# A change to a kernel

A Trainium2 kernel in Tile for eight cores. Each change is traced through the code before it is run; then its result is given, and at the end why.

## The inputs

From the reference program:

~~~python
kernel_name = 'mk_conv_attn_hybrid_d2_conv_nhwc1024_r4_ac42e3'
~~~

The reference program's inputs, by name, type and shape, before any split over the cores:

~~~text
x: bfloat16 [16, 16, 16, 256]
L0_conv_t: bfloat16 [16]
L0_conv_weights1: bfloat16 [16, 16, 16, 2]
L0_conv_ke_weights: bfloat16 [4, 8, 32]
L0_conv_ke_bias: bfloat16 [1, 1, 32]
L1_attn_W_q: bfloat16 [256, 256]
L1_attn_W_k: bfloat16 [256, 256]
L1_attn_W_v: bfloat16 [256, 256]
L1_attn_W_o: bfloat16 [256, 256]
L1_ffn_router_w: bfloat16 [256, 8]
L1_ffn_w_fc: bfloat16 [8, 256, 1024]
L1_ffn_w_proj: bfloat16 [8, 1024, 256]
~~~

## The kernel

This version passes the check below.

~~~python
import math
import ml_dtypes
import numpy as np
import concourse.bass as bass
import concourse.tile as tile
from concourse import mybir
from concourse.replica_groups import (
    PhysicalAddress,
    get_dma_mask_from_physical,
    logical_to_physical_core_id,
)
W = 96
FILL = {}
F32 = mybir.dt.float32
BF16 = mybir.dt.bfloat16
ALU = mybir.AluOpType
AF = mybir.ActivationFunctionType
AX = mybir.AxisListType
NEG = -1.0e30
class _WarmPE:
    def __init__(self, nc):
        self.nc, self.n, self.zero, self.spare = nc, 0, None, None
    def fill(self):
        cols = FILL.get(self.n, 0) if self.spare is not None else 0
        while cols > 0:
            c = min(cols, 128)
            self.nc.tensor.matmul(self.spare[:, 0:c], self.zero[:, 0:128], self.zero[:, 0:c], start=True, stop=True)
            cols -= c
        self.n += 1
    def matmul(self, *args, **kw):
        self.fill()
        return self.nc.tensor.matmul(*args, **kw)
    def transpose(self, *args, **kw):
        self.fill()
        return self.nc.tensor.transpose(*args, **kw)
def input_shard_spec():
    return {"x": (("core_a", "core_b", "hbm"), None, None, None)}
def _consts():
    P = 128
    l = np.arange(256)
    m = np.arange(16)
    ang = 2 * np.pi * np.outer(l, m) / 256.0
    F = np.concatenate([np.cos(ang), -np.sin(ang)], axis=1)
    sc = np.where(m == 0, 1.0, 2.0) / 256.0
    Gr = (np.cos(ang) * sc).T
    Gi = (-np.sin(ang) * sc).T
    Gi[0] = 0.0
    G = np.concatenate([Gr, Gi], axis=0)
    q = np.arange(P)
    cmask = np.concatenate([np.zeros((P, P)), np.where(q[None, :] <= q[:, None], 0.0, NEG)], axis=1)
    tri = (q[:, None] < q[None, :]).astype(np.float64)
    Fp = F.reshape(2, P, 32).transpose(1, 0, 2).reshape(P, 64)
    Gz = np.zeros((P, 4, 256))
    for g in range(4):
        Gz[32 * g:32 * g + 32, g] = G
    GT = np.tile(G.reshape(32, 2, P).transpose(2, 1, 0), (1, 1, 4)).reshape(P, 256)
    gb = (q[:, None] // 32 == np.arange(4)[None, :])
    Gz = Gz.reshape(P, 1024)
    io = np.tile(np.arange(1, W + 1)[None, :], (P, 1))
    ca = np.concatenate([np.eye(P), Fp], axis=1).astype(ml_dtypes.bfloat16)
    cb = np.concatenate([Gz, cmask, tri, np.ones((P, P)), GT, io], axis=1).astype(ml_dtypes.bfloat16)
    gm = (q[:, None] // 8 == q[None, :] // 8) / 8.0
    half = 16
    fr = np.exp(np.float32(-math.log(10000.0)) * np.arange(half, dtype=np.float32) / np.float32(half)).astype(np.float32)
    ct = np.zeros((32, 3))
    ct[:, 0] = np.concatenate([fr, fr])
    ct[:, 1] = np.concatenate([np.zeros(16), np.full(16, 0.25)])
    ct[:, 2] = np.concatenate([np.zeros(16), np.full(16, np.pi / 2)])
    em = np.zeros((P, 16))
    k = np.arange(32)
    em[:32] = (k[:, None] // 8 == np.arange(16)[None, :] % 4)
    tm = ((q[:, None] // 16) % 4 == np.arange(4)[None, :])
    e8 = np.tile(np.arange(8)[None, :], (P, 1))
    cf = np.concatenate([gm, em, tm, e8, gb], axis=1).astype(np.float32)
    return ca, cb, cf, ct.astype(np.float32)
def kernel(tc, ins, outs):
    nc = tc.nc
    P = 128
    can, cbn, cfn, ctn = _consts()
    ca_d = nc.inline_tensor(can, name="cst_a")
    cb_d = nc.inline_tensor(cbn, name="cst_b")
    cf_d = nc.inline_tensor(cfn, name="cst_f")
    ct_d = nc.inline_tensor(ctn, name="cst_t")
    out = outs[0]
    PE = mybir.EngineType.PE
    from contextlib import ExitStack, nullcontext
    with ExitStack() as st:
        cp = st.enter_context(tc.sbuf_pool(name="cp", bufs=1))
        wp = st.enter_context(tc.sbuf_pool(name="wp", bufs=1))
        sp = st.enter_context(tc.sbuf_pool(name="sp", bufs=2))
        s3 = st.enter_context(tc.sbuf_pool(name="s3", bufs=3))
        ps = st.enter_context(tc.psum_pool(name="ps", bufs=2))
        pz = st.enter_context(tc.psum_pool(name="pz", bufs=1))
        pe = _WarmPE(nc)
        def psum(tag, shape, dt, name):
            return (ps if tag in "abh" else pz).tile(shape, dt, name=name, tag=tag)
        x = []
        xv = ins["x"].rearrange("b t i c -> (b t i) c").rearrange("(n p) c -> p n c", p=P)
        def load(eng, shape, dt, src, name, pool=cp):
            t = pool.tile(shape, dt, name=name)
            eng.dma_start(out=t[:], in_=src)
            return t
        xa = load(nc.sync, [P, 2, 2, 256], BF16, xv.rearrange("p (b n) c -> p b n c", b=2), "xa")
        x = [xa[:, 0], xa[:, 1]]
        ca = load(nc.sync, [P, can.shape[1]], BF16, ca_d[:, :], "ca")
        tb = load(nc.sync, [32, 16], BF16, ins["L0_conv_t"][:].partition_broadcast(32), "tb")
        ct = load(nc.sync, [32, 3], F32, ct_d[:, :], "ct")
        w8 = cp.tile([P, 16, 16, 2], BF16, name="w8")
        nc.sync.dma_start(out=w8[:].rearrange("p o x r -> p (o x r)"),
                          in_=ins["L0_conv_weights1"].rearrange("i o x r -> i (o x r)").partition_broadcast(8))
        cf = load(nc.sync, [P, cfn.shape[1]], F32, cf_d[:, :], "cf")
        keb = load(nc.sync, [32, 32], BF16, ins["L0_conv_ke_weights"].rearrange("h c m -> (h c) m"), "keb")
        kbb = load(nc.sync, [P, 32], BF16,
                   ins["L0_conv_ke_bias"].rearrange("a b m -> (a b m)").partition_broadcast(P), "kbb")
        Wqk = {}
        for nm in ("o", "q", "k", "v"):
            Wqk[nm] = load(nc.gpsimd, [P, 2, 256], BF16, ins["L1_attn_W_" + nm].rearrange("(k p) d -> p k d", p=P), "W" + nm)
        Rb = load(nc.sync, [P, 2, 8], BF16, ins["L1_ffn_router_w"].rearrange("(k p) e -> p k e", p=P), "Rb")
        cb = load(nc.sync, [P, cbn.shape[1]], BF16, cb_d[:, :], "cb")
        wfa = wp.tile([P, 8, 2, 1024], BF16, name="wfa")
        wpa = wp.tile([P, 8, 8, 256], BF16, name="wpa")
        for e in range(8):
            nc.sync.dma_start(out=wfa[:, e], in_=ins["L1_ffn_w_fc"][e].rearrange("(k p) f -> p k f", p=P))
            nc.sync.dma_start(out=wpa[:, e], in_=ins["L1_ffn_w_proj"][e].rearrange("(k p) d -> p k d", p=P))
        wfc = [wfa[:, e] for e in range(8)]
        wpj = [wpa[:, e] for e in range(8)]
        ident = ca[:, 0:128]
        Fm = ca[:, 128:192].rearrange("p (k m) -> p k m", k=2)
        Gz = cb[:, 0:1024].rearrange("p (g l) -> p g l", g=4)
        cmask = cb[:, 1024:1280]
        tri = cb[:, 1280:1408]
        ones = cb[:, 1408:1536]
        GT = cb[:, 1536:1792].rearrange("p (k m) -> p k m", k=2)
        iota1 = cb[:, 1792:1792 + W]
        gm = cf[:, 0:128]
        em = cf[0:32, 128:144]
        tm = cf[:, 144:148]
        e8 = cf[:, 148:156]
        gb = cf[:, 156:160]
        freq, ph4, phs = ct[:, 0:1], ct[:, 1:2], ct[:, 2:3]
        wz = cp.tile([P, 256], BF16, name="wz")
        mh = cp.tile([P, 4], F32, name="mh")
        E = cp.tile([32, 16], F32, name="E")
        wt = cp.tile([P, 2, 16, 2], F32, name="wt")
        WBD = cp.tile([P, 32, 4, 16], BF16, name="WBD")
        WBA = cp.tile([P, 16, 4, 16], BF16, name="WBA")
        ab8 = cp.tile([P, 16, 16], BF16, name="ab8")
        awb = cp.tile([P, 2, 16], BF16, name="awb")
        rn = cp.tile([P, 16, 2], F32, name="rn")
        def timestep():
            v = nc.vector
            a_ = cp.tile([32, 16], F32, name="a_")
            u_ = cp.tile([32, 16], F32, name="u_")
            r_ = cp.tile([32, 16], F32, name="r_")
            v.tensor_scalar(a_[:], tb[:], freq, None, ALU.mult)
            yield
            v.tensor_scalar(u_[:], a_[:], 1.0 / (2 * math.pi), ph4, ALU.mult, ALU.add)
            yield
            MAGIC = 12582912.0
            v.tensor_scalar(u_[:], u_[:], MAGIC, None, ALU.add)
            yield
            v.tensor_scalar(u_[:], u_[:], MAGIC, None, ALU.subtract)
            yield
            C1 = 6.28125
            C2 = float(np.float32(np.round((2 * math.pi - C1) * 2**21) / 2**21))
            C3 = 2 * math.pi - C1 - C2
            src = a_
            for c in (C1, C2, C3):
                v.scalar_tensor_tensor(r_[:], u_[:], -c, src[:], ALU.mult, ALU.add)
                src = r_
                yield
            v.tensor_scalar(r_[:], r_[:], phs, 3.1415925, ALU.add, ALU.min)
            yield
            v.tensor_scalar(r_[:], r_[:], -3.1415925, None, ALU.max)
            nc.scalar.activation(E[:], r_[:], AF.Sin)
        kef = cp.tile([32, 32], F32, name="kef")
        def conv_weights():
            Em = cp.tile([32, 16, 16], F32, name="Em")
            nc.vector.tensor_tensor(Em[:], E[:].unsqueeze(2).to_broadcast([32, 16, 16]),
                                    em.unsqueeze(1).to_broadcast([32, 16, 16]), ALU.mult)
            pt = psum("h", [P, 2, 32], F32, "pt")
            for h in range(2):
                pe.matmul(pt[:, h, :], Em[:].rearrange("k t i -> k (t i)")[:, h * 128:(h + 1) * 128], kef[:],
                                 start=True, stop=True)
            return pt
        def conv_weights2(pt):
            nc.vector.tensor_tensor(wt[:].rearrange("p h x r -> p h (x r)"), pt[:],
                                    kbb[:].unsqueeze(1).to_broadcast([P, 2, 32]), ALU.add)
        w8r = w8[:].rearrange("p o x r -> p (x r) o")
        def expand(t):
            if t == 1:
                nc.scalar.activation(WBD[:, :, t, :], w8r, AF.Copy, scale=tm[:, t:t + 1])
            else:
                nc.vector.tensor_scalar(WBD[:, :, t, :], w8r, tm[:, t:t + 1], None, ALU.mult)
        a8 = cp.tile([P, 16, 16], F32, name="a8")
        sq8 = cp.tile([P, 16, 16, 2], F32, name="sq8")
        def abs_weights():
            nc.scalar.activation(sq8[:], w8[:], AF.Square)
        def abs_weights2():
            nc.gpsimd.tensor_tensor(a8[:], sq8[:, :, :, 0], sq8[:, :, :, 1], ALU.add)
        def expand_abs():
            for t in range(4):
                nc.vector.tensor_scalar(WBA[:, :, t, :], ab8[:], tm[:, t:t + 1], None, ALU.mult)
        def conv_norm():
            sq = cp.tile([P, 2, 16, 2], F32, name="sq")
            nc.vector.tensor_tensor(sq[:], wt[:], wt[:], ALU.mult)
            aw = cp.tile([P, 2, 16], F32, name="aw")
            nc.vector.tensor_tensor(aw[:], sq[:, :, :, 0], sq[:, :, :, 1], ALU.add)
            nc.scalar.activation(awb[:], aw[:], AF.Sqrt)
            nc.scalar.preload_act_table(AF.Exp)
        def conv_norm2():
            pn = psum("h", [P, 16, 2], F32, "pn")
            for xx in range(16):
                for g in range(2):
                    r = slice(64 * g, 64 * g + 64)
                    pe.matmul(pn[r, xx, :], WBA[r, xx].rearrange("p t o -> p (t o)"), awb[r, :, xx],
                                     start=True, stop=True)
            nc.vector.tensor_scalar(rn[:], pn[:], 1e-12, 1.0, ALU.add, ALU.max)
            nc.vector.reciprocal(rn[:], rn[:])
        WoT = cp.tile([P, 2, 256], BF16, name="WoT")
        A = cp.tile([P, 2, 256], BF16, name="A")
        B = cp.tile([P, 2, 264], BF16, name="B")
        Rc = cp.tile([P, 2, 8], F32, name="Rc")
        Rhl = cp.tile([P, 2, 16], BF16, name="Rhl")
        GRhl = cp.tile([P, 4, 16], BF16, name="GRhl")
        Rf = cp.tile([P, 2, 8], F32, name="Rf")
        def router_a():
            pR = psum("h", [P, 8], F32, "pR")
            for k in range(2):
                pe.matmul(pR[:], ones, Rb[:, k, :], start=(k == 0), stop=(k == 1))
            return pR
        def router_b(pR):
            for k in range(2):
                nc.vector.scalar_tensor_tensor(Rc[:, k, :], pR[:], -1.0 / 256, Rf[:, k, :], ALU.mult, ALU.add)
            nc.vector.tensor_copy(Rhl[:, :, 0:8], Rc[:])
            nc.vector.tensor_tensor(Rhl[:, :, 8:16], Rc[:], Rhl[:, :, 0:8], ALU.subtract)
        def router_c():
            pGR = psum("h", [P, 8], F32, "pGR")
            i = 0
            for h in range(2):
                for k in range(2):
                    pe.matmul(pGR[:], GT[:, k, :], Rhl[:, k, 8 * h:8 * h + 8], start=(i == 0), stop=(i == 3))
                    i += 1
            pWR = psum("b", [P, 2, 16], F32, "pWR")
            for ek in range(2):
                for dk in range(2):
                    pe.matmul(pWR[:, ek, :], Wqk["o"][:, dk, ek * 128:(ek + 1) * 128], Rhl[:, dk, :],
                                     start=(dk == 0), stop=(dk == 1))
            return pGR, pWR
        WR = cp.tile([P, 2, 8], F32, name="WR")
        GR = cp.tile([P, 4, 8], F32, name="GR")
        wrh = cp.tile([P, 2, 8], F32, name="wrh")
        WRhl = cp.tile([P, 2, 2, 8], BF16, name="WRhl")
        def router_d(pGR, pWR):
            nc.vector.tensor_copy(wrh[:], pWR[:, :, 0:8])
            gbb = gb.unsqueeze(2).to_broadcast([P, 4, 8])
            nc.vector.tensor_tensor(GR[:], pGR[:].unsqueeze(1).to_broadcast([P, 4, 8]), gbb, ALU.mult)
            nc.vector.tensor_tensor(WR[:], pWR[:, :, 8:16], wrh[:], ALU.add)
            nc.vector.tensor_copy(GRhl[:, :, 0:8], GR[:])
            nc.vector.tensor_tensor(GRhl[:, :, 8:16], GR[:], GRhl[:, :, 0:8], ALU.subtract)
            nc.vector.tensor_copy(WRhl[:, 0], WR[:])
            nc.vector.tensor_tensor(WRhl[:, 1], WR[:], WRhl[:, 0], ALU.subtract)
        def router_e():
            pBR = psum("h", [P, 2, 8], F32, "pBR")
            for dk in range(2):
                i = 0
                for h in range(2):
                    for ek in range(2):
                        pe.matmul(pBR[:, dk, :], Wqk["v"][:, ek, dk * 128:(dk + 1) * 128], WRhl[:, h, ek, :],
                                         start=(i == 0), stop=(i == 3))
                        i += 1
            nc.vector.tensor_copy(B[:, :, 256:264], pBR[:])
        def weight_products0():
            pw = psum("h", [P, 2, 256], BF16, "pw")
            for ek in range(2):
                for dk in range(2):
                    pe.transpose(pw[:, dk, ek * 128:(ek + 1) * 128], Wqk["o"][:, ek, dk * 128:(dk + 1) * 128], ident)
            nc.scalar.copy(WoT[:], pw[:])
        def weight_products1():
            pA = psum("h", [P, 2, 256], F32, "pA")
            for dk in range(2):
                for ek in range(2):
                    pe.matmul(pA[:, dk, :], Wqk["q"][:, ek, dk * 128:(dk + 1) * 128], Wqk["k"][:, ek, :],
                                     start=(ek == 0), stop=(ek == 1))
            nc.scalar.activation(A[:], pA[:], AF.Copy, scale=1.0 / 16)
        def weight_products2():
            pB = psum("h", [P, 2, 256], F32, "pB")
            for dk in range(2):
                for ek in range(2):
                    pe.matmul(pB[:, dk, :], Wqk["v"][:, ek, dk * 128:(dk + 1) * 128], WoT[:, ek, :],
                                     start=(ek == 0), stop=(ek == 1))
            nc.scalar.copy(B[:, :, 0:256], pB[:])
        xT = cp.tile([P, 2, 2, 256], BF16, name="xT")
        def conv_px():
            pxs = []
            for b in range(2):
                px = psum("ab"[b], [P, 2, 256], BF16, "px")
                for k in range(2):
                    for n in range(2):
                        pe.transpose(px[:, k, n * 128:(n + 1) * 128], x[b][:, n, k * 128:(k + 1) * 128], ident)
                pxs.append(px)
            return pxs
        def conv_front(pxs, fill):
            gst = cp.tile([P, 2, 2, 2], F32, name="gst")
            bs = cp.tile([P, 2, 2, 6], F32, name="bs")
            for b in range(2):
                for k in range(2):
                    nc.vector.bn_stats(bs[:, b, k, :], pxs[b][:, k, :])
                nc.scalar.copy(xT[:, b], pxs[b][:])
            for b in range(2):
                for k in range(2):
                    nc.vector.bn_aggr(gst[:, b, k, :], bs[:, b, k, :])
                    fill()
            gs4 = gst[:].rearrange("p b k s -> p (b k) s")
            g2 = cp.tile([P, 4], F32, name="g2")
            nc.vector.tensor_tensor(g2[:], gs4[:, :, 0], gs4[:, :, 0], ALU.mult)
            fill()
            nc.vector.tensor_tensor(gs4[:, :, 1], gs4[:, :, 1], g2[:], ALU.add)
            for _ in range(5):
                fill()
            return gs4
        def conv_pg(gs4):
            pg = psum("g", [P, 4, 2], F32, "pg")
            pe.matmul(pg[:].rearrange("p a b -> p (a b)"), gm, gs4.rearrange("p a b -> p (a b)"),
                             start=True, stop=True)
            return pg
        def conv_front2(pg, fill):
            gs = cp.tile([P, 4, 2], F32, name="gs")
            nc.vector.tensor_copy(gs[:], pg[:])
            gv = cp.tile([P, 4], F32, name="gv")
            nc.vector.tensor_tensor(gv[:], gs[:, :, 0], gs[:, :, 0], ALU.mult)
            nc.vector.scalar_tensor_tensor(gv[:], gs[:, :, 1], 1e-5, gv[:], ALU.add, ALU.subtract)
            grs = cp.tile([P, 4], F32, name="grs")
            nc.gpsimd.tensor_tensor(grs[:], gv[:], mh[:], ALU.pow)
            nm = cp.tile([P, 2, 4], BF16, name="nm")
            nc.vector.tensor_scalar(nm[:, 0, :], gs[:, :, 0], -1.0, None, ALU.mult)
            nc.vector.scalar_tensor_tensor(nm[:, 1, :], gs[:, :, 0], -1.0, nm[:, 0, :], ALU.mult, ALU.subtract)
            fill()
            Fs = cp.tile([P, 2, 2, 32], BF16, name="Fs")
            for b in range(2):
                nc.vector.tensor_tensor(Fs[:, b], Fm, grs[:, 2 * b:2 * b + 2].unsqueeze(2).to_broadcast([P, 2, 32]),
                                        ALU.mult)
            return nm, Fs
        def conv_mid(nm, Fs):
            pf = psum("g", [P, 2, 2, 2, 16], F32, "pf")
            for b in range(2):
                first = True
                for j in range(2):
                    for k in range(2):
                        pe.matmul(pf[:, b].rearrange("p n r x -> p n (r x)"),
                                         nm[:, j, 2 * b + k:2 * b + k + 1].to_broadcast([P, P]),
                                         Fs[:, b, k, :].unsqueeze(1).to_broadcast([P, 2, 32]),
                                         start=(first and b == 0), stop=False, skip_group_check=True)
                        first = False
                for n in range(2):
                    for k in range(2):
                        pe.matmul(pf[:, b, n].rearrange("p r x -> p (r x)"), xT[:, b, k, n * 128:(n + 1) * 128],
                                         Fs[:, b, k, :], start=False, stop=(k == 1), skip_group_check=True)
            return pf
        Z = cp.tile([P, 16, 3, 2, 2], BF16, name="Z")
        def conv_mid2(pf):
            t1 = cp.tile([P, 2, 2, 2, 16], F32, name="t1")
            t2 = cp.tile([P, 2, 2, 2, 16], F32, name="t2")
            wre = wt[:, :, :, 0].unsqueeze(2).to_broadcast([P, 2, 2, 16])
            wim = wt[:, :, :, 1].unsqueeze(2).to_broadcast([P, 2, 2, 16])
            for b in range(2):
                nc.vector.tensor_tensor(t1[:, b], pf[:, b], wre, ALU.mult)
                nc.vector.tensor_tensor(t2[:, b], pf[:, b], wim, ALU.mult)
            zv = Z[:].rearrange("p x c b h -> p c b h x")
            nc.vector.tensor_tensor(zv[:, 1], t1[:, :, :, 0, :], t2[:, :, :, 1, :], ALU.subtract)
            nc.vector.tensor_tensor(zv[:, 2], t1[:, :, :, 1, :], t2[:, :, :, 0, :], ALU.add)
            nc.vector.scalar_tensor_tensor(zv[:, 0], t1[:, :, :, 1, :], -1.0, t2[:, :, :, 0, :], ALU.mult, ALU.subtract)
        def conv_mix(po):
            for xx in range(16):
                for ri in range(2):
                    for g in range(2):
                        r = slice(64 * g, 64 * g + 64)
                        pe.matmul(po[r, xx], WBD[r, 2 * xx + ri].rearrange("p t o -> p (t o)"),
                                         Z[r, xx, 1 - ri:3 - ri].rearrange("p c b h -> p (c b h)"),
                                         start=(ri == 0), stop=(ri == 1))
        def conv_back(po):
            OF = cp.tile([P, 2, 2, 2, 16], BF16, name="OF")
            pov = po[:].rearrange("p x (r b h) -> p b h r x", r=2, b=2)
            rnb = rn[:].rearrange("p x h -> p h x").unsqueeze(2).to_broadcast([P, 2, 2, 16])
            for b in range(2):
                nc.vector.tensor_tensor(OF[:, b], pov[:, b], rnb, ALU.mult)
            yield
            pot = psum("g", [P, P], BF16, "pot")
            pe.transpose(pot[:], OF[:].rearrange("p b h r x -> p (b h r x)"), ident)
            OFT = cp.tile([P, P], BF16, name="OFT")
            nc.vector.tensor_copy(OFT[:], pot[:])
            pc = {}
            for b in range(2):
                pc[b] = [psum("ab"[b], [P, 256], F32, "pc") for n in range(2)]
                for n in range(2):
                    pe.matmul(pc[b][n][:], ident, x[b][:, n, :], start=True, stop=False)
            yield
            for b in range(2):
                for n in range(2):
                    pe.matmul(pc[b][n][:], OFT[:], Gz[:, 2 * b + n, :], start=False, stop=True)
            yield pc, OFT
        def token_logits(OFT):
            tl = psum("g", [P, 4, 8], F32, "tlp")
            for g in range(4):
                b, n = divmod(g, 2)
                for k in range(2):
                    for h in range(2):
                        pe.matmul(tl[:, g, :], xT[:, b, k, n * 128:(n + 1) * 128], Rhl[:, k, 8 * h:8 * h + 8],
                                         start=(k == 0 and h == 0), stop=False)
                for h in range(2):
                    pe.matmul(tl[:, g, :], OFT[:], GRhl[:, g, 8 * h:8 * h + 8], start=False, stop=(h == 1))
            t = cp.tile([P, 2, 2, 8], F32, name="tl")
            nc.scalar.copy(t[:].rearrange("p b n e -> p (b n) e"), tl[:])
            return t
        def ln_stats(src, rs_out, nm):
            mv = cp.tile([P, 2, 2], F32, name="mv" + nm)
            bs = sp.tile([P, 2, 6], F32, name="bs2")
            for n in range(2):
                nc.vector.bn_stats(bs[:, n, :], src[n])
            for n in range(2):
                nc.vector.bn_aggr(mv[:, n, :], bs[:, n, :])
            ve = cp.tile([P, 2], F32, name="ve" + nm)
            nc.vector.tensor_scalar(ve[:], mv[:, :, 1], 1e-5, None, ALU.add)
            nc.gpsimd.tensor_tensor(rs_out[:], ve[:], mh[:, 0:2], ALU.pow)
            return mv
        def ln_apply(src, dst, mv, rs, nm):
            nmr = cp.tile([P, 1], F32, name="nmr" + nm)
            nc.vector.scalar_tensor_tensor(nmr[:], mv[:, 1, 0:1], -1.0, rs[:, 1:2], ALU.mult, ALU.mult)
            nc.vector.tensor_scalar(dst[:, 0, :], src[0], mv[:, 0, 0:1], rs[:, 0:1], ALU.subtract, ALU.mult)
            nc.scalar.activation(dst[:, 1, :], src[1], AF.Identity, bias=nmr[:], scale=rs[:, 1:2])
        T2s, lgs, Ms = {}, {}, {}
        def mask(b, pS):
            if b:
                both = psum("g", [P, 384], F32, "pS")
            for qt in (1, 0):
                kv = 128 * (qt + 1)
                pS[qt] = both[:, 256 - 256 * qt:384 - 128 * qt] if b else psum("h", [P, 256], F32, "pS")
                pe.matmul(pS[qt][:, :kv], ident, cmask[:, 256 - kv:256], start=(b == 0 or qt == 1), stop=False,
                          skip_group_check=True)
        def attn_stage(b, pc, tl):
            tg = "ab"[b]
            xn = cp.tile([P, 2, 256], BF16, name=f"xn{b}")
            rs1 = cp.tile([P, 2], F32, name=f"rs1{b}")
            src = [t[:] for t in pc]
            mv = ln_stats(src, rs1, f"1{b}")
            yield
            ln_apply(src, xn, mv, rs1, f"1{b}")
            T1 = cp.tile([P, 2, 256], F32, name=f"T1{b}")
            for n in range(2):
                nc.scalar.copy(T1[:, n, :], pc[n][:])
            xnT = cp.tile([P, 2, 256], BF16, name=f"xnT{b}")
            yield
            pxt = psum("h" if b == 0 else "acc", [P, 2, 256], BF16, "pxt")
            for n in range(2):
                if n:
                    yield
                for k in range(2):
                    pe.transpose(pxt[:, k, n * 128:(n + 1) * 128], xn[:, n, k * 128:(k + 1) * 128], ident)
            nc.vector.tensor_copy(xnT[:], pxt[:])
            pS, V = {}, cp.tile([P, 2, 264], BF16, name=f"V{b}")
            mask(b, pS)
            yield
            uT = cp.tile([P, 2, 256], BF16, name=f"uT{b}")
            pu = [psum(tg, [P, 256], F32, "pu") for _ in range(2)]
            for dk in range(2):
                for k in range(2):
                    pe.matmul(pu[dk][:], A[:, k, dk * 128:(dk + 1) * 128], xnT[:, k, :],
                                     start=(k == 0), stop=(k == 1))
            nc.scalar.copy(uT[:, 0, :], pu[0][:])
            nc.scalar.copy(uT[:, 1, :], pu[1][:])
            yield
            def values(n):
                pv = psum(tg, [P, 264], F32, "pv")
                for k in range(2):
                    pe.matmul(pv[:], xnT[:, k, n * 128:(n + 1) * 128], B[:, k, :],
                                     start=(k == 0), stop=(k == 1))
                nc.scalar.copy(V[:, n, :], pv[:])
            values(0)
            for qt in (1, 0):
                kv = 128 * (qt + 1)
                for k in range(2):
                    pe.matmul(pS[qt][:, :kv], uT[:, k, qt * 128:(qt + 1) * 128],
                                     xnT[:, k, :kv], start=False, stop=(k == 1), skip_group_check=True)
            values(1)
            yield
            T2 = cp.tile([P, 2, 256], F32, name=f"T2{b}")
            lg = cp.tile([P, 2, 8], F32, name=f"lg{b}")
            nmx, pr, sm, rsm, prT, pO = {}, {}, {}, {}, {}, {}
            for qt in (1, 0):
                kv = 128 * (qt + 1)
                nmx[qt] = sp.tile([P, 1], F32, name="nmx")
                nc.vector.tensor_reduce(nmx[qt][:], pS[qt][:, :kv], AX.X, ALU.max, negate=True)
                pr[qt] = sp.tile([P, 256], BF16, name="pr")
                sm[qt] = sp.tile([P, 1], F32, name="sm")
                exps[b] = nc.scalar.activation(pr[qt][:, :kv], pS[qt][:, :kv], AF.Exp, bias=nmx[qt][:],
                                               accum_out=sm[qt][:])
            yield
            for qt in (1, 0):
                kv = 128 * (qt + 1)
                rsm[qt] = sp.tile([P, 1], F32, name="rsm")
                nc.vector.reciprocal(rsm[qt][:], sm[qt][:])
                pT = psum(tg, [P, 256], BF16, "pT")
                for kt in range(qt + 1):
                    pe.transpose(pT[:, kt * 128:(kt + 1) * 128], pr[qt][:, kt * 128:(kt + 1) * 128], ident)
                prT[qt] = sp.tile([P, 256], BF16, name="prT")
                (nc.scalar.copy if qt else nc.vector.tensor_copy)(prT[qt][:, :kv], pT[:, :kv])
            yield
            for qt in (1, 0):
                pO[qt] = psum("h" if b == 0 else "bg"[qt], [P, 264], F32, "pO")
                for kt in range(qt + 1):
                    pe.matmul(pO[qt][:], prT[qt][:, kt * 128:(kt + 1) * 128], V[:, kt, :],
                                     start=(kt == 0), stop=(kt == qt))
                nc.vector.scalar_tensor_tensor(lg[:, qt, :], pO[qt][:, 256:264], rsm[qt][:], tls[0][:, b, qt, :], ALU.mult, ALU.add)
                nc.vector.scalar_tensor_tensor(T2[:, qt, :], pO[qt][:, 0:256], rsm[qt][:], T1[:, qt, :], ALU.mult, ALU.add)
            T2s[b], lgs[b] = T2, lg
            yield
        exps, tls, Cs, wss, Ps = {}, {}, {}, {}, {}
        def route_stage(b):
            tg = "ab"[b]
            T2, lg = T2s[b], lgs[b]
            top = cp.tile([P, 2, 8], F32, name=f"top{b}")
            tix = cp.tile([P, 2, 8], mybir.dt.uint32, name=f"tix{b}")
            for n in (1, 0):
                nc.vector.max(top[:, n, :], lg[:, n, :])
            xn2 = cp.tile([P, 2, 256], BF16, name=f"xn2{b}")
            rs2 = cp.tile([P, 2], F32, name=f"rs2{b}")
            src = [T2[:, 0, :], T2[:, 1, :]]
            mv = ln_stats(src, rs2, f"2{b}")
            for n in (1, 0):
                nc.vector.max_index(tix[:, n, :], top[:, n, :], lg[:, n, :])
            OH = cp.tile([P, 2, 2, 8], F32, name=f"OH{b}")
            nc.vector.tensor_tensor(OH[:], e8.unsqueeze(1).unsqueeze(1).to_broadcast([P, 2, 2, 8]),
                                    tix[:, :, 0:2].unsqueeze(3).to_broadcast([P, 2, 2, 8]), ALU.is_equal)
            M = cp.tile([P, 2, 8], BF16, name=f"M{b}")
            nc.vector.tensor_tensor(M[:], OH[:, :, 0, :], OH[:, :, 1, :], ALU.add)
            pp = psum(tg, [P, 2, 8], F32, "pp")
            pe.matmul(pp[:].rearrange("p a b -> p (a b)"), tri, M[:].rearrange("p a b -> p (a b)"),
                             start=True, stop=False, skip_group_check=True)
            pe.matmul(pp[:, 1, :], ones, M[:, 0, :], start=False, stop=True, skip_group_check=True)
            P1 = cp.tile([P, 2, 8], BF16, name=f"P1{b}")
            nc.vector.scalar_tensor_tensor(P1[:], pp[:], 1.0, M[:], ALU.add, ALU.mult)
            Pm = cp.tile([P, 2, 8, W], BF16, name=f"Pm{b}")
            def onehot(e0, e1):
                for n in range(2):
                    nc.vector.tensor_tensor(Pm[:, n, e0:e1], iota1.unsqueeze(1).to_broadcast([P, e1 - e0, W]),
                                            P1[:, n, e0:e1].unsqueeze(2).to_broadcast([P, e1 - e0, W]), ALU.is_equal)
            onehot(0, 2)
            ln_apply(src, xn2, mv, rs2, f"2{b}")
            Ms[b], Ps[b] = (xn2, Pm), (M, P1)
            yield
            dl = cp.tile([P, 2], F32, name=f"dl{b}")
            nc.vector.tensor_tensor(dl[:], top[:, :, 0], top[:, :, 1], ALU.subtract)
            nc.vector.tensor_tensor(dl[:], dl[:], rs2[:], ALU.mult)
            th = cp.tile([P, 2], F32, name=f"th{b}")
            nc.scalar.activation(th[:], dl[:], AF.Tanh, scale=0.5)
            cw = cp.tile([P, 2, 2], F32, name=f"cw{b}")
            nc.vector.tensor_scalar(cw[:, :, 0], th[:], 0.5, 0.5, ALU.mult, ALU.add)
            nc.vector.tensor_scalar(cw[:, :, 1], th[:], -0.5, 0.5, ALU.mult, ALU.add)
            nc.vector.tensor_tensor(OH[:], OH[:], cw[:].unsqueeze(3).to_broadcast([P, 2, 2, 8]), ALU.mult)
            Cb = cp.tile([P, 2, 8], BF16, name=f"C{b}")
            nc.vector.tensor_tensor(Cb[:], OH[:, :, 0, :], OH[:, :, 1, :], ALU.add)
            for e in range(2, 8, 2):
                onehot(e, e + 2)
            Cs[b] = Cb
        def slot_weights(b):
            xn2, Pm = Ms[b]
            pws = psum("g", [W, 8], F32, "pws")
            for e in range(8):
                for n in range(2):
                    pe.matmul(pws[:, e:e + 1], Pm[:, n, e, :], Cs[b][:, n, e:e + 1], start=(n == 0), stop=(n == 1))
            ws = cp.tile([W, 8], F32, name=f"ws{b}")
            nc.vector.tensor_copy(ws[:], pws[:])
            wss[b] = ws
        xes, PTs, hTs, yTs, accs = {}, {}, {}, {}, {}
        def gather(s):
            b, e = divmod(s, 8)
            xn2, Pm = Ms[b]
            pg = psum("g", [P, 2, 2 * W], F32, "pgt")
            for k in range(2):
                for n in range(2):
                    pe.matmul(pg[:, k, :], xn2[:, n, k * 128:(k + 1) * 128],
                                     Pm[:, n, e:e + 2, :].rearrange("p e w -> p (e w)"), start=(n == 0), stop=(n == 1))
            xe = sp.tile([P, 2, 2 * W], BF16, name="xe")
            nc.vector.tensor_copy(xe[:], pg[:])
            for i in range(2):
                xes[s + i] = xe[:, :, i * W:(i + 1) * W]
        def weights_t(s):
            b, e = divmod(s, 8)
            Pm = Ms[b][1]
            ptr = psum("ab"[s // 8], [W, 2, 2, 128], BF16, "ptr")
            for i in range(2):
                for n in range(2):
                    pe.transpose(ptr[:, i, n, :], Pm[:, n, e + i, :], ident)
            PT = s3.tile([W, 2, 2, 128], BF16, name="PT")
            nc.vector.tensor_copy(PT[:], ptr[:])
            for i in range(2):
                PTs[s + i] = PT[:, i]
        def fc(s, hb):
            e = s % 8
            if hb == 0:
                hTs[s] = sp.tile([P, 8, W], BF16, name="hT")
            ph = psum("h", [P, 4, W], F32, "ph")
            for f4 in range(4):
                f = hb * 4 + f4
                for k in range(2):
                    pe.matmul(ph[:, f4, :], wfc[e][:, k, f * 128:(f + 1) * 128], xes[s][:, k, :],
                                     start=(k == 0), stop=(k == 1))
            with nullcontext():
                nc.scalar.activation(hTs[s][:, hb * 4:hb * 4 + 4, :], ph[:], AF.Gelu)
        def proj(s):
            e = s % 8
            py = psum("a", [P, 2, W], F32, "py")
            for dd in range(2):
                for f in range(8):
                    pe.matmul(py[:, dd, :], wpj[e][:, f, dd * 128:(dd + 1) * 128], hTs[s][:, f, :],
                                     start=(f == 0), stop=(f == 7))
            yT = sp.tile([P, 2, W], BF16, name="yT")
            nc.vector.tensor_copy(yT[:], py[:])
            yTs[s] = yT
        def proj_direct(s):
            e = s % 8
            py = psum("a", [W, 256], F32, "pyd")
            for f in range(8):
                pe.matmul(py[:], hTs[s][:, f, :], wpj[e][:, f, :], start=(f == 0), stop=(f == 7))
            y = s3.tile([W, 256], BF16, name="y")
            nc.vector.tensor_scalar(y[:], py[:], wss[s // 8][:, e:e + 1], None, ALU.mult)
            yTs[s] = y
        def yback(s):
            pyt = psum("ab"[s // 8], [W, 256], BF16, "pyt")
            for dd in range(2):
                pe.transpose(pyt[:, dd * 128:(dd + 1) * 128], yTs[s][:, dd, :], ident)
            y = s3.tile([W, 256], BF16, name="y")
            nc.vector.tensor_scalar(y[:], pyt[:], wss[s // 8][:, s % 8:s % 8 + 1], None, ALU.mult)
            yTs[s] = y
        def scatter(s):
            b, e = divmod(s, 8)
            if e == 0:
                accs[b] = psum("acc", [P, 2, 256], F32, "acc")
            acc = accs[b]
            for n in range(2):
                pe.matmul(acc[:, n, :], PTs[s][:, n, :], yTs[s][:], start=(e == 0 and n == 0), stop=(e == 7),
                                 skip_group_check=True)
        def max_count():
            pk = psum("g", [1, 2, 8], F32, "pk")
            for b in range(2):
                for n in range(2):
                    pe.matmul(pk[:, b, :], ones[:, 0:1], Ps[b][0][:, n, :], start=(n == 0), stop=(n == 1))
            mc = cp.tile([1, 1], mybir.dt.int32, name="mc")
            nc.vector.tensor_reduce(mc[:], pk[:].rearrange("p b e -> p (b e)"), AX.X, ALU.max)
            return mc
        def overflow(mc):
            cnt = nc.values_load(mc[:], min_val=0, max_val=256, skip_runtime_bounds_check_because="a count of 256 tokens")
            Cm = cp.tile([P, 8, 4], F32, name="Cm")
            xT2 = cp.tile([P, 2, 512], BF16, name="xT2")
            hD = cp.tile([P, 8, 512], BF16, name="hD")
            with tc.If(cnt > W):
                for b in range(2):
                    xn2 = Ms[b][0]
                    nc.vector.scalar_tensor_tensor(Cm[:, :, 2 * b:2 * b + 2].rearrange("p e n -> p n e"), Ps[b][1][:], W + 0.5,
                                                   Cs[b][:], ALU.is_gt, ALU.mult)
                    ptx = psum("b", [P, 2, 256], BF16, "ptx")
                    for n in range(2):
                        for k in range(2):
                            pe.transpose(ptx[:, k, n * 128:(n + 1) * 128], xn2[:, n, k * 128:(k + 1) * 128], ident)
                    nc.vector.tensor_copy(xT2[:, :, 256 * b:256 * b + 256], ptx[:])
                with tc.For_i(0, 8) as e:
                    for f in range(8):
                        pd = psum("h", [P, 512], F32, "pd")
                        for k in range(2):
                            pe.matmul(pd[:], wfa[:, bass.ds(e, 1), k, f * 128:(f + 1) * 128].rearrange("p a f -> p (a f)"),
                                             xT2[:, k, :], start=(k == 0), stop=(k == 1))
                        nc.scalar.activation(hD[:, f, :], pd[:], AF.Gelu)
                    for b in range(2):
                        for n in range(2):
                            pye = psum("b", [P, 256], F32, "pye")
                            for f in range(8):
                                pe.matmul(pye[:], hD[:, f, (2 * b + n) * 128:(2 * b + n + 1) * 128],
                                                 wpa[:, bass.ds(e, 1), f, :].rearrange("p a f -> p (a f)"),
                                                 start=(f == 0), stop=(f == 7))
                            nc.vector.scalar_tensor_tensor(
                                T2s[b][:, n, :], pye[:], Cm[:, bass.ds(e, 1), 2 * b + n:2 * b + n + 1].rearrange("p a f -> p (a f)"),
                                T2s[b][:, n, :], ALU.mult, ALU.add)
        evs = [cp.tile([P, 7, 2, 256], BF16, name="every0")]
        evs += [cp.tile([P, 7, 1, 256], BF16, name=f"every1{n}") for n in range(2)]
        def send(b, cc):
            acc, T2 = accs[b], T2s[b]
            parts = [(0, 2)] if b == 0 else [(0, 1), (1, 2)]
            mine = []
            for n0, n1 in parts:
                m = cp.tile([P, n1 - n0, 256], BF16, name=f"mine{b}{n0}")
                for n in range(n0, n1):
                    nc.vector.tensor_tensor(m[:, n - n0, :], acc[:, n, :], T2[:, n, :], ALU.add)
                mine.append(m)
            slots = [0] if b == 0 else [1, 2]
            for arm in tc.SwitchCoreId([mybir.EngineType.Pool], n=128):
                rank = arm.logical % 8
                base = arm.logical - rank
                phys = [logical_to_physical_core_id(base + r, 0, trn_type="TRN2") for r in range(8)]
                dst = PhysicalAddress.from_phys(phys[0])
                masks = [get_dma_mask_from_physical(p, phys[0]) for p in phys]
                if rank == 0 and b == 0:
                    cc.wait_entry_barrier(synchronizes=[t[:] for t in evs])
                for i, m in zip(slots, mine):
                    ev = evs[i]
                    if rank:
                        cc.remote_dma(ev[:, rank - 1], m[:], remote_sem=cc.sems[i], pid=dst.pnc, routing_id=dst.rid,
                                      dma_engine_mask=masks[rank])
                    else:
                        cc.wait_inc(cc.sems[i], sum(m.bit_count() for m in masks[1:]), acquire=[ev[:]])
            of = out.rearrange("b t i c -> (b t i) c").rearrange("(r b n p) c -> b p r n c", r=8, b=2, p=P)
            if b == 0:
                nc.sync.dma_start(out=of[b][:, 0], in_=mine[0][:])
                for r in range(1, 8):
                    nc.sync.dma_start(out=of[b][:, r], in_=evs[0][:, r - 1])
            else:
                for n, eng in ((0, nc.sync), (1, nc.scalar)):
                    eng.dma_start(out=of[b][:, 0, n], in_=mine[n][:, 0])
                for n, eng in ((0, nc.sync), (1, nc.scalar)):
                    eng.dma_start(out=of[b][:, 1:8, n], in_=evs[1 + n][:, :, 0])
        def step(s, more=()):
            if s < 16:
                fc(s, 0)
            if 3 <= s < 19:
                scatter(s - 3)
            if s < 16:
                fc(s, 1)
            for m in more:
                m()
            if s % 2 == 1 and s + 1 < 16:
                gather(s + 1)
            if 2 <= s < 18:
                if s - 2 < 15:
                    yback(s - 2)
            if s % 2 == 0 and s < 16:
                weights_t(s)
            if 1 <= s < 17:
                (proj if s - 1 < 15 else proj_direct)(s - 1)
        V_, S_, G_ = mybir.EngineType.DVE, mybir.EngineType.Activation, mybir.EngineType.Pool
        with tc.manual_schedule(engines={PE, V_, S_, G_}):
            nc.vector.memset(wz[:], 0.0)
            pe.zero = wz
            pe.spare = psum("acc", [P, 128], F32, "warm")
            nc.gpsimd.memset(mh[:], -0.5)
            nc.scalar.preload_act_table(AF.Sin)
            ts = timestep()
            pxs = conv_px()
            gs4 = conv_front(pxs, lambda: next(ts, None))
            for _ in ts:
                pass
            expand(1)
            pg = conv_pg(gs4)
            weight_products0()
            abs_weights()
            weight_products1()
            nc.gpsimd.tensor_copy(kef[:], keb[:])
            nc.gpsimd.tensor_copy(Rf[:], Rb[:])
            nc.scalar.preload_act_table(AF.Sqrt)
            pt = [None]
            def fill():
                expand(0)
                pt[0] = conv_weights()
                expand(2)
            nm, Fs = conv_front2(pg, fill)
            abs_weights2()
            for t in evs:
                nc.gpsimd.memset(t[:].rearrange("p r n c -> p (r n c)"), 0.0)
            expand(3)
            pf = conv_mid(nm, Fs)
            conv_weights2(pt[0])
            pR = router_a()
            conv_mid2(pf)
            nc.scalar.activation(ab8[:].rearrange("p x o -> p o x"), a8[:], AF.Sqrt)
            conv_norm()
            po = psum("a", [P, 16, 8], F32, "po")
            conv_mix(po)
            expand_abs()
            router_b(pR)
            conv_norm2()
            cbk = conv_back(po)
            next(cbk)
            pGR, pWR = router_c()
            next(cbk)
            pc, OFT = next(cbk)
            router_d(pGR, pWR)
            at = [attn_stage(b, pc[b], None) for b in range(2)]
            next(at[0])
            weight_products2()
            router_e()
            next(at[1])
            next(at[0])
            tls[0] = token_logits(OFT)
            while True:
                for b in range(2):
                    if next(at[b], at) is at:
                        at[b] = None
                if at[0] is None and at[1] is None:
                    break
                at = [a or iter(()) for a in at]
        with tc.collective(replica_groups=[list(range(8))], shared_outs=[t[:] for t in evs], sems=3) as cc:
            with tc.manual_schedule(engines={PE}):
                ro0, ro1 = route_stage(0), route_stage(1)
                next(ro0)
                gather(0)
                next(ro0, None)
                for s in range(11):
                    if s == 3:
                        pe.spare = None
                    step(s, {2: [lambda: slot_weights(0), lambda: next(ro1), lambda: next(ro1, None)],
                             7: [lambda: slot_weights(1)]}.get(s, ()))
                    if s == 7:
                        mc = max_count()
            overflow(mc)
            send(0, cc)
            with tc.manual_schedule(engines={PE}):
                for s in range(11, 19):
                    step(s)
            send(1, cc)
~~~

## The check

Each version is built for the chip and then run in the instruction-level simulator with its race detector on. The run must end, and the outputs must be finite and agree with the reference within bounds. A version can fail by a data race, a semaphore race, a deadlock, NaN or inf, wrong values, a read of memory that it has not written, or a refusal by the build. The simulator fills memory that was never written with NaN and refuses most reads of bytes that still belong to an earlier tile. Tile gives a tile its slot at its first write; tiles of one tag take their slots in the order in which the code first writes them, while other ready work may be reordered; a deadlock over slots is found when the kernel is built.

## Change 1, to the kernel above

~~~diff
--- before.py
+++ after.py
@@ -10,7 +10,7 @@
     logical_to_physical_core_id,
 )
 W = 96
-FILL = {}
+FILL = {0: 2464, 8: 2176, 17: 544, 37: 928, 186: 1400, 191: 800, 234: 2600, 236: 1700, 240: 700}
 F32 = mybir.dt.float32
 BF16 = mybir.dt.bfloat16
 ALU = mybir.AluOpType
@@ -450,7 +450,7 @@
                 nc.scalar.copy(T1[:, n, :], pc[n][:])
             xnT = cp.tile([P, 2, 256], BF16, name=f"xnT{b}")
             yield
-            pxt = psum("h" if b == 0 else "acc", [P, 2, 256], BF16, "pxt")
+            pxt = psum("hg"[b], [P, 2, 256], BF16, "pxt")
             for n in range(2):
                 if n:
                     yield
~~~

### Trace

1. The diff, hunk by hunk.
 - `FILL` gains nine keys. `_WarmPE.fill` now issues matmuls into `pe.spare` (tag "acc", pool `pz`, one slot, `[P,128]` F32), reading `wz`.
 - `pxt` for b=1 moves from tag "acc" to tag "g" (`pz`, one slot). For b=0 it stays on "h". The shape stays `[P,2,256]` BF16, 1024 bytes per partition.

2. Operands of the fill. `c = min(cols, 128)`, so key 0 (2464) gives 19 matmuls of 128 columns and one of 32; key 186 (1400) gives 10 of 128 and one of 120; key 240 (700) gives 5 and one of 60. The stationary operand is `zero[:, 0:128]`, the moving one `zero[:, 0:c]`, both within `wz` `[P,256]` BF16 in SBUF; the output `spare[:, 0:c]` is within 128 F32 columns, 512 bytes, one bank. Does anyone write `wz` before the first read? `nc.vector.memset(wz[:], 0.0)` covers it and is traced before `conv_px`, so Tile orders the first fill after it.

3. Where do the keys fall? Counting `pe` calls:
 - `conv_px` 16 (0-15), `conv_pg` 16, `weight_products0` 17-20, `weight_products1` 21-24, `conv_weights` 25-26.
 - `conv_mid` 27-42, `router_a` 43-44, `conv_mix` 64 (45-108), `conv_norm2` 32 (109-140), `router_c` 141-148.
 - `conv_back` 149-157, `weight_products2` 158-161, `router_e` 162-169, `token_logits` 24 (170-193).
 - The attention loop follows: b=0 `pxt` 194-197, mask 198-199, b=1 `pxt` n=0 200-201, b=0 `pu` 202-205, b=1 `pxt` n=1 206-207, mask 208-209, then 210-217 (b=0), 218-221, 222-229 (b=1), `pT` b=0 230-232, `pO` b=0 233-235, `pT` b=1 236-238, `pO` b=1 239-241.
 Every key is thus at or below 240, inside the first manual schedule; none falls inside `tc.If` or `tc.For_i`.

4. Does a fill break an open accumulation group? Key 37 lands in `conv_mid` b=1, keys 186 and 191 in `token_logits`, 234 between the two `pO` matmuls of qt=1, and 240 likewise. A fill has `start=True`, which by the Trainium skill's PSUM page clears the bits of the whole 2 KiB bank on the written quadrants, but only that bank. `spare` holds the "acc" slot; the open groups are in "g", "h" or "b". Tags a, b, h take six banks and g, acc one each, eight in all, so no bank is shared. Their partial sums survive.

5. Does the "acc" slot deadlock? With `spare` first written at call 0 and last written before call 240, any "acc" tile first written in between would wait for a release that comes later on the same PE queue. The former b=1 `pxt` at call 200 would have done that; it is now `psum("hg"[b], ...)`, hence "g". The remaining users of "acc" are `accs[0]`, first written in `scatter(0)` at step 3, and `accs[1]` at step 11. Both follow the last fill in PE order, so the slot frees. `accs[1]` still waits for `send(0, cc)`, traced earlier, to read `accs[0]`.

6. Does stale `spare` content enter `acc`? `scatter` starts with `start=(e == 0 and n == 0)`, which clears the bank; n=1 then overwrites with its bits clear. The zeros and bits left by the fills do not matter.

7. The "g" order near the new tile: `tlp` (170-193), `pxt` b=1 (200-207), `both` (208 on), `pO[1]` of b=1 (239), then `pgt` and the others. `tlp` is read only by `nc.scalar.copy(t[:]...)`, traced before the loop, so call 200 waits for an earlier ACT instruction. Between calls 201 and 206 only b=0 `pu` on tag "a" runs, with `yield` between halves; nothing there touches "g". `both` at 208 waits for `nc.vector.tensor_copy(xnT[:], pxt[:])`, traced immediately before `mask(b, pS)`. That copy needs only calls 200-207, so no cycle forms.

8. Is `pxt` read completely written? Four transposes, k and n each 0 and 1, cover 2x256 columns before the copy. Each 128-column output has an even count and unit step, so the bf16 pairing rule does no harm. Afterwards `both` begins with `start=True` at qt=1; qt=0 with start False meets cleared bits in its disjoint columns 256-383 and overwrites. `pO[1]` takes "g" only after the max and Exp reads of both qt, traced two stages earlier.

9. A tile written but never read, `spare`, is released after its accessors; the fills stay in PE order. No engine reads that bank during them, so no collision arises.

10. Forecast: no fault was found. The riskiest access is the b=1 `pxt` in the single "g" slot between `tlp` and `both`; it is closed by the ACT copy of `tlp` and the DVE copy to `xnT`, both traced before the next claimant. The change should pass.

Verdict before the run: it passes the check (chance of passing: 94 in 100).

### Result

The version passed the check.

## Why change 1 passed

A near version deadlocked:

~~~text
concourse.bass_interp.DeadlockException: Deadlock detected!
Tile pxt_615 (needed by I-616, InstMatmult from kernel.py::35) is waiting for a slot of tag 'acc' of pool 'pz' (bufs=1); all of that tag's slots are held by warm_189.
If the tiles on a line above must be live at the same time, raise bufs= for their tag or give some of them another tag.
Core 0, ins I-617, InstMatmult from kernel.py::35 deadlocked waiting for instruction I-616, InstMatmult from kernel.py::35 to start in instruction I-617
Core 0, ins I-621, InstMatmult from kernel.py::32 deadlocked waiting for instruction I-617, InstMatmult from kernel.py::35 to start in instruction I-621
[cut]
~~~

From that version to this one:

~~~diff
--- before.py
+++ after.py
@@ -451,5 +451,5 @@
             xnT = cp.tile([P, 2, 256], BF16, name=f"xnT{b}")
             yield
-            pxt = psum("h" if b == 0 else "acc", [P, 2, 256], BF16, "pxt")
+            pxt = psum("hg"[b], [P, 2, 256], BF16, "pxt")
             for n in range(2):
                 if n:
~~~

The easiest place to break was the single "acc" slot of `pz`. Tile gives a slot at the first write, so with `FILL = {}` the tile `pe.spare` never took one, and the b=1 `pxt` could sit on "acc". With the new keys the first fill comes at `pe` call 0 and the last at call 240, the first matmul of `fc(0, 0)` in step 0. The b=1 `pxt` is first written at call 192, between them in the manually scheduled PE order.

The near version kept `"h" if b == 0 else "acc"`. Its message says `pxt_615` waits for tag 'acc' (bufs=1), "held by warm_189": the slot cannot be released until fills that stand behind the waiting transpose have run.

`psum("hg"[b], [P, 2, 256], BF16, "pxt")` removes that wait. On "g" the earlier holder `tlp` is read by `nc.scalar.copy`, traced before the loop, and the next holder `both` follows the copy to `xnT`. The next "acc" user, `accs[0]`, is first written in `scatter(0)` at step 3, after call 240. The fills write only the "acc" bank, so by the Trainium skill's PSUM page their start flag clears no bits of groups in other banks.

On a chip. No chip run of this version is shown, and a pass in the simulator leaves that open.

The trace in hindsight. The forecast was right. Step 5 decided it, and the near version's message confirms its cycle. Step 3's "`conv_px` 16 (0-15)" is false: 2x2x2 gives 8 calls, 0-7. "`conv_weights` 25-26" is 17-18, "`weight_products2` 158-161" is 150-153 and "`token_logits` 24 (170-193)" is 162-185. Hence "Every key is thus at or below 240, inside the first manual schedule" is false: that schedule ends at 233, and 234, 236 and 240 begin `pp`, `gather(0)` and `fc(0, 0)`.

Step 4 misplaces 37 (first of `conv_mix`), 186 (first b=0 `pxt`), 191 (b=0 mask, qt=0), 234 and 240. Its "the open groups are in "g", "h" or "b"" is false too: only the fill at 191 meets an open group, `pS[1]` of b=0 on "h". Steps 5 and 7 put `pxt` at "call 200"; it is 192. Step 7's "`both` at 208" is 200. Every call range in step 3 after `conv_px`, and every call number in step 7, is eight too high. The orderings survive the recount.

To carry over. When a change makes a formerly unwritten tile of a one-slot tag written, count its first write and its last access, read or write, in the traced order and check that no other tile of that tag is first written between them.
